# A change to a kernel

A Trainium2 kernel in raw Bass. Each change is traced through the code before it is run; then its result is given, and at the end why.

## The inputs

From the reference program:

~~~python
kernel_name = 'mk_flamingo_gated_d2_seqx_r4_b6da94'
~~~

The reference program's inputs, by name, type and shape:

~~~text
x: float32 [4, 512, 512]
ctx_2048: float32 [4, 512, 512]
mask_BxSxS2_ff0: float32 [4, 512, 512]
g_xattn: float32 [2]
g_ffn: float32 [2]
L0_ffn_w_r: float32 [512]
L0_ffn_b_r: float32 []
L0_ffn_w1: float32 [512, 2048]
L0_ffn_b1: float32 [2048]
L0_ffn_w2: float32 [2048, 512]
L0_ffn_b2: float32 [512]
L1_xattn_wq: float32 [512, 512]
L1_xattn_bq: float32 [512]
L1_xattn_wk: float32 [512, 512]
L1_xattn_bk: float32 [512]
L1_xattn_wv: float32 [512, 512]
L1_xattn_bv: float32 [512]
L1_xattn_wo: float32 [512, 512]
L1_xattn_bo: float32 [512]
L1_ffn_W1: float32 [2048, 512]
L1_ffn_W2: float32 [512, 2048]
~~~

## The kernel

This version passes the check below. Parts that the changes do not touch are left out, as marked.

~~~python
from contextlib import ExitStack
import concourse.bass as bass
from concourse import mybir
F32 = mybir.dt.float32
BF16 = mybir.dt.bfloat16
I32 = mybir.dt.int32
I16 = mybir.dt.int16
F32R = mybir.dt.float32r
FP8 = mybir.dt.float8e4
ALU = mybir.AluOpType
ACT = mybir.ActivationFunctionType
AX = mybir.AxisListType
P = 128
# ... lines 14 to 17 left out
ROUND = 1.5 * 2.0 ** 23
LOW = 2.0 ** 14
TURN = ROUND + LOW
# ... lines 21 to 23 left out
def rows(ap, b):
    return ap[b].rearrange("(t p) c -> p t c", p=P)
class Link:
    def __init__(self, eng, semaphore, per, b):
        self.eng, self.sem, self.per, self.b, self.count = eng, semaphore, per, b, 0
# ... lines 29 to 34 left out
def layer_norm_stats(dve, link, src, stats):
    for t in range(src.shape[1]):
        dve.bn_stats(stats[:, t, :], src[:, t, :]).then_inc(link.sem, 1)
        link.count += 1
# ... lines 39 to 60 left out
):
    with ExitStack() as ctx:
        sh = Shared()
        C = x.shape[2]
# ... lines 65 to 80 left out
def layer0(nc, sh, x, ctx_in, g_xattn, g_ffn, w_r, b_r, w1, b1, w2, b2, wq, wk, wv, wo, x_mid):
    B, S, C = x.shape
    DF = w1.shape[1]
    T = S // P
    CT_ = C // P
# ... lines 86 to 93 left out
    with ExitStack() as ctx:
# ... lines 95 to 101 left out
        def sem(name):
            return ctx.enter_context(nc.semaphore(name))
        K = 1024
        xn = sb("xn", [P, T, C])
# ... lines 106 to 125 left out
        stats = sb("stats", [P, T, 6])
# ... lines 127 to 163 left out
        x_loaded = sem("x_loaded")
# ... lines 165 to 173 left out
        ctxT_psum = sem("ctxT_psum")
# ... lines 175 to 205 left out
        with nc.Block() as block:
# ... lines 207 to 262 left out
            def _(act):
# ... lines 264 to 268 left out
                act.dma_start(b1_col[:, :], b1.rearrange("(f p) -> p f", p=P),
                              allow_slow_non_contiguous=True).then_inc(consts_loaded, 16)
# ... lines 271 to 454 left out
            def _(dve):
# ... lines 456 to 528 left out
                def whole_weights():
                    link = Link(dve, chain_w, 0, 0)
                    dve.wait_ge(xsel_psum, 4 * B)
                    for i in range(2):
# ... lines 533 to 538 left out
                        for t in range(CT_):
                            dve.tensor_scalar(w[:, t, :], w[:, t, :], sh.w_inv[:, i, t:t + 1], ROUND,
                                              ALU.mult, ALU.add).then_inc(link.sem, 1)
# ... lines 542 to 544 left out
                def feed_forward(b, more):
# ... lines 546 to 554 left out
                    for j in range(JT):
                        dve.wait_ge(osel_psum, b * JT + j + 1)
                        dve.tensor_tensor(osel[:, j, :], psum[j][:, :], b2_row[:, :], ALU.add).then_inc(osel_ready, 1)
# ... lines 558 to 561 left out
                    for t in range(T):
                        dve.wait_ge(ffn_psum, b * T + t + 1)
                        dve.scalar_tensor_tensor(xres[:, b, t, :], psum[4 + t][:, :], gate_f0, xres[:, b, t, :],
                                                 ALU.mult, ALU.add).then_inc(x2_ready, 1)
                dve.memset(primer[:, 0:1], 0.0).then_inc(x1_ready, 1)
                link = Link(dve, chain_a, CHAIN_A, 0)
                dve.wait_ge(x_loaded, 16)
# ... lines 569 to 580 left out
def layer1(nc, sh, x_mid, ctx_in, mask, bq, bk, bv, bo, bw1, bw2, out):
    B, S, C = x_mid.shape
    DF = bw1.shape[0]
    T = S // P
    CT_ = C // P
    FT = DF // P
    FQ = DF // 512
    HEADS = 16
    HD = C // HEADS
    HPG = P // HD
    GROUPS = HEADS // HPG
# ... lines 592 to 597 left out
    v_dram = nc.dram_tensor("v_dram", (B, S, C), F32, kind="Internal").ap()
    with ExitStack() as ctx:
# ... lines 600 to 606 left out
        def sem(name):
            return ctx.enter_context(nc.semaphore(name))
# ... lines 609 to 620 left out
        bq_col = sb("bq_col", [P, CT_])
        bk_col = sb("bk_col", [P, CT_])
# ... lines 623 to 631 left out
        bw_inv = sb("bw_inv", [P, 2])
# ... lines 633 to 635 left out
        xn = sb("xn2", [P, T, C])
        stats = sb("stats2", [P, T, 6])
# ... lines 638 to 642 left out
        rstd_q = sb("rstd_q", [P, T])
        shift_q = sb("shift_q", [P, T])
        scale_q = sb("scale_q", [P, T])
        inv_q = sb("inv_q", [P, T])
        held = sb("held", [P, 16])
        amax = sb("amax", [P, T])
        scale = sb("scale", [P, T])
# ... lines 650 to 657 left out
        vv = sb("vv", [P, T, C])
# ... lines 659 to 665 left out
        x_in = at("x_in2", [P, T, C], F32, x_at)
# ... lines 667 to 680 left out
        q_hi = at("q_hi", [P, CT_, S], F32R, xres_at)
# ... lines 682 to 687 stand in the diff
        bias_cols_loaded = sem("bias_cols_loaded")
# ... lines 689 to 700 left out
        bw_inv_ready = sem("bw_inv_ready")
        bw_rounded = sem("bw_rounded")
        bw_clipped = sem("bw_clipped")
        bwT_psum = sem("bwT_psum")
        bwT_ready = [sem("bwT_ready_even"), sem("bwT_ready_odd")]
        xq_loaded = sem("xq_loaded")
        c_loaded = sem("c_loaded2")
        ctxT_psum = sem("ctxT_psum2")
        ctxT_hi_ready = sem("ctxT_hi_ready2")
        ctxT_lo_ready = sem("ctxT_lo_ready2")
        k_psum = sem("k_psum")
        k_hi_ready = sem("k_hi_ready")
        k_lo_ready = sem("k_lo_ready")
        k_saved = sem("k_saved")
        v_psum = sem("v_psum")
        v_ready = sem("v_ready")
        v_saved = sem("v_saved")
        rstd_q_ready = sem("rstd_q_ready")
        xnq_ready = sem("xnq_ready")
        inv_q_ready = sem("inv_q_ready")
        xnq_rounded = sem("xnq_rounded")
        sx_ready = sem("sx_ready")
        sxrow_psum = sem("sxrow_psum")
        sxrow_ready = sem("sxrow_ready")
        q_psum = sem("q_psum")
        q_scaled = sem("q_scaled")
        q_hi_ready = sem("q_hi_ready")
        q_lo_ready = sem("q_lo_ready")
        q_saved = sem("q_saved")
        x_loaded = sem("x_loaded2")
        m_loaded = sem("m_loaded")
        vv_loaded = sem("vv_loaded")
        k4_loaded = [sem(f"k4_loaded_{g}") for g in range(GROUPS)]
        q4_loaded = [sem(f"q4_loaded_{g}") for g in range(GROUPS)]
        chain2 = sem("chain2")
        qx_ready = sem("qx_ready")
        qxT_psum = sem("qxT_psum")
# ... lines 738 to 765 left out
        HG = 2 * GROUPS
        UH = UNITS // HG
        GU = UNITS // GROUPS
# ... lines 769 to 788 left out
        with nc.Block() as block:
            @block.gpsimd
            def _(pool):
                def save_keys(b):
                    pool.wait_ge(k_hi_ready, b * CT_ + CT_)
                    pool.wait_ge(k_lo_ready, b * CT_ + CT_)
                    for i, part in enumerate((k_hi, k_lo)):
                        pool.dma_start(k_dram[b, i].rearrange("(c p) s -> p c s", p=P),
                                       part[:, :, :].bitcast(F32)).then_inc(k_saved, 16)
                def save_values(b):
                    pool.wait_ge(v_ready, b * T + T)
                    pool.dma_start(rows(v_dram, b), v_out[b][:, :, :]).then_inc(v_saved, 16)
                def save_queries(b):
                    pool.wait_ge(q_hi_ready, b * CT_ + CT_)
                    pool.wait_ge(q_lo_ready, b * CT_ + CT_)
                    for i, part in enumerate((q_hi, q_lo)):
                        pool.dma_start(q_dram[b, i].rearrange("(c p) s -> p c s", p=P),
# ... lines 806 to 813 stand in the diff
                        pool.tensor_tensor(xres[:, t, :], xres[:, t, :], xn[:, t, :], ALU.add).then_inc(x3_ready, 1)
# ... lines 815 to 817 left out
            def _(sp):
# ... lines 819 to 825 stand in the diff
                                     k_dram[b, part, P * g:P * (g + 1), :].rearrange("(r d) s -> d r s", d=HD)
                                     ).then_inc(k4_loaded[g], 16)
                def load_queries(b, g):
                    for i, part in enumerate((0, 0, 1, 1)):
                        sp.dma_start(q4[HD * i:HD * (i + 1), HPG * g:HPG * (g + 1), :].bitcast(F32),
# ... lines 831 to 878 stand in the diff
                        sp.dma_start(x_in[:, :, :], rows(x_mid, b + 1)).then_inc(x_loaded, 16)
                        for g in range(GROUPS):
                            sp.wait_ge(score_psum, b * UNITS + GU * (g + 1))
                            sp.wait_ge(k_saved, 32 * (b + 2))
                            sp.wait_ge(q_saved, 32 * (b + 2))
                            load_keys(b + 1, g)
                            load_queries(b + 1, g)
                        sp.wait_ge(masked_ready, (b + 1) * UNITS)
                        sp.dma_start(m_in[:, :, :], rows(mask, b + 1)).then_inc(m_loaded, 16)
                        sp.wait_ge(av_psum, (b + 1) * HG)
                        sp.wait_ge(v_saved, 16 * (b + 2))
                        sp.dma_start(vv[:, :, :], rows(v_dram, b + 1)).then_inc(vv_loaded, 16)
                    sp.wait_ge(x_done, b * T + T + 1)
                    sp.dma_start(rows(out, b), xres[:, :, :]).then_inc(out_stored, 16)
                sp.wait_ge(out_stored, 16 * B + 1)
            @block.scalar
            def _(act):
# ... lines 896 to 899 left out
                def turned_context(b, tiles):
                    for c in tiles:
                        act.wait_ge(ctxT_psum, b * CT_ + c + 1)
                        act.copy(ctxT[b % 2][0][:, c, :], psum[CONTEXT_BANKS[c]][:, :]).then_inc(ctxT_hi_ready, 1)
                def magnitude(i, k):
                    n = 4 * i + k
                    act.wait_ge(bw_loaded[i][k], 16)
                    if n >= 2:
# ... lines 908 to 920 stand in the diff
                def key_highs(b, tiles):
                    for c in tiles:
                        act.wait_ge(k_psum, b * CT_ + c + 1)
                        if b and c == 0:
                            act.wait_ge(k_saved, 32 * b)
                        act.activation(k_hi[:, c, :], psum[c % 2][:, :], ACT.Identity,
                                       bias=bk_col[:, c:c + 1]).then_inc(k_hi_ready, 1)
# ... lines 928 to 939 stand in the diff
                        act.wait_ge(qxT_psum, 2 * n + i + 1)
                        act.activation(qxT[:, 2 * i:2 * i + 2, :], psum_i[banks[i]][:, :], ACT.Identity,
                                       bias=low_col[:, 0:1]).then_inc(qxT_ready, 1)
                def query_scales(b):
                    act.wait_ge(sxrow_psum, b + 1)
                    act.copy(sx_row[:, :], psum[7][:, :]).then_inc(sxrow_ready, 1)
                def query_highs(b):
                    for c in range(CT_):
                        act.wait_ge(q_scaled, b * CT_ + c + 1)
# ... lines 949 to 973 stand in the diff
                        u = s - LAG
                        if 0 <= u < UNITS and u % 2 == 1:
                            hg, r, nt = unit(u)
# ... lines 977 to 981 left out
                        if s < UNITS:
# ... lines 983 to 988 left out
                            act.activation(probs[:, u % 4, :], psum[u % SCORE_BANKS][:, :], ACT.Exp, scale=-1.0,
# ... lines 990 to 995 left out
                def hidden(b, t):
                    for f in range(FQ):
# ... lines 998 to 1000 left out
                        act.activation(hact[:, t % 3, 512 * f:512 * f + 512], psum[2 + f][:, :], ACT.Silu,
                                       scale=h_unit[:, t:t + 1]).then_inc(h_ready, 1)
                def round_hidden(b, t):
                    act.wait_ge(h_inv_ready, b + 1)
                    act.activation(hact[:, t % 3, :], hact[:, t % 3, :], ACT.Identity, scale=h_inv[:, t:t + 1],
                                   bias=turn_col[:, 0:1]).then_inc(h_rounding, 1)
                def hidden_turned(b, t, banks):
                    for i in banks:
                        act.wait_ge(hqT_psum, (b * T + t) * 2 + i + 1)
                        act.activation(hqT[:, t % 2, 8 * i:8 * i + 8, :], psum_i[i][:, :], ACT.Identity,
# ... lines 1011 to 1029 left out
                turned_context(0, range(CT_))
                act.wait_ge(linear_psum, 4 * CT_ + 1)
                act.copy(swo_row[:, :], psum[7][:, :]).then_inc(swo_ready, 1)
# ... lines 1033 to 1038 stand in the diff
                    batch(b)
            @block.tensor
            def _(pe):
# ... lines 1042 to 1046 left out
                def context(b, tiles):
                    pe.wait_ge(c_loaded, b * 16 + 16)
                    for c in tiles:
# ... lines 1050 to 1054 left out
                        mm.then_inc(ctxT_psum, 1)
                def keys(b, tiles):
                    for o in tiles:
                        if o >= 2:
                            pe.wait_ge(k_lo_ready, b * CT_ + o - 1)
                        for c in range(CT_):
                            if o == 0:
                                pe.wait_ge(ctxT_lo_ready, b * CT_ + c + 1)
                            mm = three(psum[o % 2][:, :], [p[:, c, o * P:(o + 1) * P] for p in wkT],
                                       [p[:, c, :] for p in ctxT[b % 2]], c == 0, c == CT_ - 1)
                        mm.then_inc(k_psum, 1)
# ... lines 1066 to 1074 left out
                def turn_rows(rounded, banks=(0, 1)):
                    for c in range(CT_):
                        for t in range(T):
                            mm = pe.transpose(psum_b[banks[c // 2]][:, (c % 2) * C + t * P:(c % 2) * C + (t + 1) * P],
                                              low_halves(rounded[:, t, c * P:(c + 1) * P]), ident_b[:, :])
                        if c % 2:
# ... lines 1081 to 1093 stand in the diff
                        if o >= 2:
# ... lines 1095 to 1098 left out
                        mm.then_inc(q_psum, 1)
# ... lines 1100 to 1107 stand in the diff
                        if n >= 3:
                            pe.wait_ge(bwT_ready[(n - 3) % 2], 4 * i + (n - 3) // 2 + 1)
                        for j in range(8):
                            if i == 0:
                                o = (j % 4) * C + (2 * half + j // 4) * P
                            else:
                                o = (8 * half + j) * P
# ... lines 1115 to 1138 stand in the diff
                    pe.matmul(psum[u % SCORE_BANKS][:, :], q4[:, h, nt * P:(nt + 1) * P], k4[:, h, :],
# ... lines 1140 to 1264 left out
                for i, (w, ready) in enumerate(((wk_in, wqT_ready), (wv_in, woT_ready))):
                    for c in range(CT_):
                        pe.wait_ge(ready, c + 1)
# ... lines 1268 to 1275 left out
                mm.then_inc(linear_psum, 1)
# ... lines 1277 to 1282 stand in the diff
                    batch(b)
            @block.vector
            def _(dve):
# ... lines 1286 to 1288 left out
                dve.memset(turn_col[:, :], TURN).then_inc(chain1, 1)
                dve.memset(low_col[:, :], -LOW).then_inc(chain1, 1)
                dve.tensor_scalar(swq_col[:, :], sh.w_scale[:, 0, :], Q_SCALE, None, ALU.mult).then_inc(chain1, 1)
# ... lines 1292 to 1303 left out
                def bw_unit(link, i):
                    dve.wait_ge(bw_sum_psum, i + 1)
                    link(dve.tensor_reduce(bw_sum[:, i:i + 1], psum[7][:, 0:4], AX.X, ALU.add))
# ... lines 1307 to 1318 stand in the diff
                def key_low(b, c):
                    dve.wait_ge(k_hi_ready, b * CT_ + c + 1)
                    dve.scalar_tensor_tensor(k_lo[:, c, :], psum[c % 2][:, :], bk_col[:, c:c + 1],
                                             k_hi[:, c, :].bitcast(F32), ALU.add, ALU.subtract).then_inc(k_lo_ready, 1)
                def biased_value(b, t):
                    if t == 0:
                        if 1 <= b <= 2:
                            dve.wait_ge(v_saved, 16 * b)
# ... lines 1327 to 1345 stand in the diff
                    dve.reciprocal(inv_q[:, :], scale_q[:, :]).then_inc(inv_q_ready, 1)
                    dve.memset(held[:, 9:10], 0.0).then_inc(sx_ready, 1)
                def scaled_queries(b):
                    dve.wait_ge(sxrow_ready, b + 1)
                    if b:
                        dve.wait_ge(q_saved, 32 * b)
                    for c in range(CT_):
                        dve.wait_ge(q_psum, b * CT_ + c + 1)
                        dve.scalar_tensor_tensor(q_raw[:, c, :], psum[(2, 3, 0, 1)[c]][:, :], swq_col[:, c:c + 1], sx_row[:, :],
                                                 ALU.mult, ALU.mult).then_inc(q_scaled, 1)
                def query_lows(b):
                    for c in range(CT_):
                        dve.wait_ge(q_hi_ready, b * CT_ + c + 1)
# ... lines 1359 to 1386 stand in the diff
                                          ALU.add).then_inc(qx_ready, 1)
                def mask_score(b, u):
# ... lines 1389 to 1394 left out
                    dve.tensor_tensor_reduce(bank[:, :], bank[:, :], m_in[:, nt, :], -1.0, LOWEST,
                                             ALU.add, ALU.min, neg_max[:, u:u + 1]).then_inc(masked_ready, 1)
# ... lines 1397 to 1400 left out
                def attend(b, link):
                    for s in range(STEPS):
                        if SCORE_BANKS <= s < UNITS:
                            mask_score(b, s)
                        if 8 <= s < 8 + T:
                            t = s - 8
                            dve.wait_ge(out_stored, b * 16 + 1)
                            if t == 0:
                                dve.wait_ge(x_loaded, b * 16 + 16)
                                dve.wait_ge(q_saved, 32 * B)
                            dve.scalar_tensor_tensor(xres[:, t, :], bo_row[:, :], gate_x1, x_in[:, t, :],
                                                     ALU.mult, ALU.add).then_inc(x_used, 1)
                        u = s - LAG
                        if 0 <= u < UNITS and u % 2 == 0:
# ... lines 1415 to 1428 left out
                        if hg is not None:
                            g, n0 = hg // 2, 2 * (hg % 2)
                            link.wait()
                            if hg == 0:
                                dve.wait_ge(v_saved, 16 * B)
                            dve.wait_ge(o_psum, b * HG + hg + 1)
                            dve.tensor_tensor(
                                xn[:, n0:n0 + 2, g * P:(g + 1) * P].rearrange("p t (r d) -> p t r d", r=HPG),
                                psum[6 + hg % 2][:, HALF:2 * HALF].rearrange("p (t r d) -> p t r d", t=2, r=HPG),
                                prob_inv[:, n0:n0 + 2, g * HPG:(g + 1) * HPG].unsqueeze(3).broadcast_to([P, 2, HPG, HD]),
                                ALU.mult).then_inc(o_ready, 1)
                def hidden_scales(b, t, link):
                    if t == 0:
                        for f in range(FQ):
                            dve.wait_ge(h_ready, b * T * FQ + f + 1)
                            dve.tensor_reduce(h_part[:, f:f + 1], hact[:, 0, 512 * f:512 * f + 512], AX.X, ALU.max,
                                              apply_absolute_value=True).then_inc(link.sem, 1)
                            link.count += 1
                        link.wait()
                        link(dve.tensor_reduce(h_amax[:, 0:1], h_part[:, :], AX.X, ALU.max))
                    else:
                        dve.wait_ge(h_ready, (b * T + t + 1) * FQ)
                        link(dve.tensor_reduce(h_amax[:, t:t + 1], hact[:, t % 3, :], AX.X, ALU.max,
                                               apply_absolute_value=True))
                    link(dve.tensor_scalar(h_scale[:, t:t + 1], h_amax[:, t:t + 1], BIT_EPS, 1.0 / QMAX,
                                           ALU.max, ALU.mult))
# ... lines 1455 to 1459 left out
                def round_hidden(t):
                    dve.tensor_scalar(hact[:, t % 3, :], hact[:, t % 3, :], h_inv[:, t:t + 1], TURN,
                                      ALU.mult, ALU.add).then_inc(hq_ready, 1)
# ... lines 1463 to 1465 left out
                def hidden_turned(b, t):
                    dve.wait_ge(hqT_psum, (b * T + t) * 2 + 2)
                    dve.tensor_scalar(hqT[:, t % 2, 8:16, :], psum_i[1][:, :], -LOW, None, ALU.add).then_inc(hqT_dve_ready, 1)
                def residual(b, t):
                    dve.wait_ge(down_psum, b * T + t + 1)
                    dve.scalar_tensor_tensor(xres[:, t, :], psum[6 + t % 2][:, :], gscale[:, t:t + 1], xres[:, t, :],
                                             ALU.mult, ALU.add).then_inc(x_done, 1)
                def batch(b):
                    more = b + 1 < B
# ... lines 1475 to 1482 left out
                    def residual_stats(t):
                        dve.wait_ge(x3_ready, b * T + t + 1)
                        dve.bn_stats(stats[:, t, :], xres[:, t, :]).then_inc(link.sem, 1)
                        link.count += 1
                    for t in range(T):
                        dve.wait_ge(out_psum, b * T + t + 1)
                        dve.scalar_tensor_tensor(xn[:, t, :], psum[(2, 3, 0, 1)[t]][:, :], gscale[:, t:t + 1], swo_row[:, :],
                                                 ALU.mult, ALU.mult).then_inc(out_scaled, 1)
# ... lines 1491 to 1495 left out
                    for t in range(T):
                        dve.tensor_scalar(xn[:, t, :], xres[:, t, :], mv[:, t, 0:1], rstd[:, t:t + 1],
                                          ALU.subtract, ALU.mult).then_inc(link.sem, 1)
                        link.count += 1
                    link.wait()
                    link(dve.tensor_reduce(amax[:, :], xn[:, :, :], AX.X, ALU.max, apply_absolute_value=True))
                    link(dve.tensor_scalar(scale[:, :], amax[:, :], BIT_EPS, 1.0 / QMAX, ALU.max, ALU.mult))
                    link(dve.reciprocal(inv[:, :], scale[:, :]))
                    link(dve.tensor_scalar(h_unit[:, :], scale[:, :], bw_mean[:, 0:1], None, ALU.mult))
# ... lines 1505 to 1519 left out
                    if more:
                        mask_first_scores(b + 1)
                    residual(b, 3)
                    assert link.count == CHAIN2, link.count
# ... lines 1524 to 1535 stand in the diff
                    project(setup_link, b)
# ... lines 1537 to 1542 left out
def kernel(**inputs):
# ... lines 1544 to 1555 left out
    x_mid = nc.dram_tensor("x_mid_dram", shape, _mybir.dt.float32, kind="Internal").ap()
    out = nc.dram_tensor("out_0_dram", shape, _mybir.dt.float32, kind="ExternalOutput").ap()
    gated_decoder(nc, *args, x_mid, out)
    r = _run(nc, [arrays], core_ids=[0])
    return r.results[0]["out_0_dram"]
~~~

## The check

Each version is built for the chip and then run in the instruction-level simulator with its race detector on. The run must end, and the outputs must be finite and agree with the reference within bounds. A version can fail by a data race, a semaphore race, a deadlock, NaN or inf, wrong values, a read of memory that it has not written, or a refusal by the build. The simulator fills memory that was never written with NaN and refuses most reads of bytes that still belong to an earlier tile.

## Change 1, to the kernel above

~~~diff
--- before.py
+++ after.py
@@ -682,6 +682,7 @@
         q_lo = at("q_lo", [P, CT_, S], F32R, probs_at)
         q_raw = at("q_raw", [P, CT_, S], F32, probs_at)
         v_out = [m_in, m_in, m_in, xn]
+        x_rows = [xn, vv]
         BWC = FT * C // 4
         bw_in = at("bw_in", [P, 4, BWC], F32, k4_at)
         magnitudes = [at(f"magnitudes{k}", [P, BWC], BF16, bw2T_at + 4 * K * k) for k in range(2)]
@@ -806,8 +807,8 @@
                                        part[:, :, :].bitcast(F32)).then_inc(q_saved, 16)
                 for b in range(B):
                     save_keys(b)
+                    save_queries(b)
                     save_values(b)
-                    save_queries(b)
                 def batch(b):
                     for t in range(T):
                         pool.wait_ge(out_scaled, b * T + t + 1)
@@ -819,7 +820,7 @@
                 def load_context(b):
                     sp.dma_start(c_in[:, :, :], rows(ctx_in, b)).then_inc(c_loaded, 16)
                 def load_rows(b):
-                    sp.dma_start(xn[:, :, :], rows(x_mid, b)).then_inc(xq_loaded, 16)
+                    sp.dma_start(x_rows[b % 2][:, :, :], rows(x_mid, b)).then_inc(xq_loaded, 16)
                 def load_keys(b, g):
                     for i, part in enumerate((0, 1, 0, 1)):
                         sp.dma_start(k4[HD * i:HD * (i + 1), HPG * g:HPG * (g + 1), :].bitcast(F32),
@@ -831,48 +832,50 @@
                                      q_dram[b, part, P * g:P * (g + 1), :].rearrange("(r d) s -> d r s", d=HD)
                                      ).then_inc(q4_loaded[g], 16)
                 load_context(0)
+                load_rows(0)
+                sp.dma_start(bq_col[:, :], bq.rearrange("(c p) -> p c", p=P),
+                             allow_slow_non_contiguous=True).then_inc(bias_cols_loaded, 16)
+                sp.dma_start(bk_col[:, :], bk.rearrange("(c p) -> p c", p=P),
+                             allow_slow_non_contiguous=True).then_inc(bias_cols_loaded, 16)
                 for k in range(4):
                     sp.dma_start(bw_in[:, k, :].rearrange("p (t c) -> p t c", t=FT // 4),
                                  bw1[BWC // C * P * k:BWC // C * P * (k + 1), :].rearrange("(t p) c -> p t c", p=P)
                                  ).then_inc(bw_loaded[0][k], 16)
-                    if k == 0:
-                        load_rows(0)
-                        sp.dma_start(bq_col[:, :], bq.rearrange("(c p) -> p c", p=P),
-                                     allow_slow_non_contiguous=True).then_inc(bias_cols_loaded, 16)
-                        sp.dma_start(bk_col[:, :], bk.rearrange("(c p) -> p c", p=P),
-                                     allow_slow_non_contiguous=True).then_inc(bias_cols_loaded, 16)
+                    if k == 1:
+                        sp.wait_ge(ctxT_psum, CT_)
+                        load_context(1)
+                        load_rows(1)
                 sp.dma_start(bv_row[:, :], bv.partition_broadcast(P)).then_inc(bias_rows_loaded, 16)
                 sp.dma_start(bo_row[:, :], bo.partition_broadcast(P)).then_inc(bias_rows_loaded, 16)
-                sp.wait_ge(ctxT_psum, CT_)
-                load_context(1)
                 sp.wait_ge(sh.x2_stored, 16 * B)
                 sp.wait_ge(qxT_psum, 2)
-                load_rows(1)
+                load_rows(2)
                 sp.wait_ge(ctxT_psum, 2 * CT_)
                 load_context(2)
                 sp.wait_ge(qxT_psum, 4)
-                load_rows(2)
+                load_rows(3)
+                sp.wait_ge(ctxT_psum, 3 * CT_)
+                load_context(3)
                 for k in range(4):
                     sp.wait_ge(bwT_psum, 2 * k + 2)
                     sp.dma_start(bw_in[:, k, :], bw2[P * k:P * (k + 1), :]).then_inc(bw_loaded[1][k], 16)
-                sp.wait_ge(ctxT_psum, 3 * CT_)
-                load_context(3)
-                sp.wait_ge(qxT_psum, 6)
-                load_rows(3)
                 sp.wait_ge(v_saved, 3 * 16)
                 sp.dma_start(m_in[:, :, :], rows(mask, 0)).then_inc(m_loaded, 16)
+                sp.wait_ge(qxT_psum, 8)
                 sp.dma_start(vv[:, :, :], rows(v_dram, 0)).then_inc(vv_loaded, 16)
                 sp.wait_ge(k_saved, 32)
                 sp.wait_ge(q_saved, 32)
+                load_queries(0, 0)
+                load_queries(0, 1)
+                sp.wait_ge(ctxT_psum, 4 * CT_)
+                sp.dma_start(x_in[:, :, :], rows(x_mid, 0)).then_inc(x_loaded, 16)
                 sp.wait_ge(bwT_psum, 16)
-                for g in range(GROUPS):
-                    load_keys(0, g)
-                    if g < 2:
-                        load_queries(0, g)
+                load_keys(0, 0)
+                load_keys(0, 1)
                 sp.wait_ge(v_psum, B * T)
                 for g in range(2, GROUPS):
+                    load_keys(0, g)
                     load_queries(0, g)
-                sp.dma_start(x_in[:, :, :], rows(x_mid, 0)).then_inc(x_loaded, 16)
                 for b in range(B):
                     if b + 1 < B:
                         sp.wait_ge(x_used, b * T + T)
@@ -908,13 +911,13 @@
                         act.wait_ge(magnitude_ready, n - 1)
                     act.activation(magnitudes[n % 2][:, :], bw_in[:, k, :], ACT.Abs,
                                    accum_out=bw_part[:, i, k:k + 1]).then_inc(magnitude_ready, 1)
-                def round_chunks(i):
+                def round_chunks(i, tiles):
                     act.wait_ge(bw_inv_ready, i + 1)
-                    for k in range(4):
+                    for k in tiles:
                         act.activation(bw_in[:, k, :], bw_in[:, k, :], ACT.Identity, scale=bw_inv[:, i:i + 1],
                                        bias=turn_col[:, 0:1]).then_inc(bw_rounded, 1)
-                def turned_bw(i):
-                    for n in range(1, 8, 2):
+                def turned_bw(i, tiles):
+                    for n in tiles:
                         act.wait_ge(bwT_psum, 8 * i + n + 1)
                         act.activation(bwT_half(i, n), bwT_bank(i, n), ACT.Identity,
                                        bias=low_col[:, 0:1], saturate=False).then_inc(bwT_ready[1], 1)
@@ -928,12 +931,12 @@
                 def normed_queries(b):
                     act.wait_ge(rstd_q_ready, b + 1)
                     for t in range(T):
-                        act.activation(xn[:, t, :], xn[:, t, :], ACT.Identity, scale=rstd_q[:, t:t + 1],
+                        act.activation(x_rows[b % 2][:, t, :], x_rows[b % 2][:, t, :], ACT.Identity, scale=rstd_q[:, t:t + 1],
                                        bias=shift_q[:, t:t + 1]).then_inc(xnq_ready, 1)
                 def rounded_queries(b):
                     act.wait_ge(inv_q_ready, b + 1)
                     for t in range(T):
-                        act.activation(xn[:, t, :], xn[:, t, :], ACT.Identity, scale=inv_q[:, t:t + 1],
+                        act.activation(x_rows[b % 2][:, t, :], x_rows[b % 2][:, t, :], ACT.Identity, scale=inv_q[:, t:t + 1],
                                        bias=turn_col[:, 0:1]).then_inc(xnq_rounded, 1)
                 def turned_rows(n, banks=(0, 1)):
                     for i in range(2):
@@ -949,25 +952,47 @@
                         act.activation(q_hi[:, c, :], q_raw[:, c, :], ACT.Identity,
                                        bias=bq_col[:, c:c + 1]).then_inc(q_hi_ready, 1)
                 def project(b):
-                    normed_queries(b)
-                    key_highs(b, range(2))
-                    if b == 0:
-                        magnitude(0, 0)
+                    more = b + 1 < B
+                    key_highs(b, range(1))
+                    if b == 2:
+                        turned_bw(0, (1,))
                     rounded_queries(b)
+                    key_highs(b, range(1, 2))
+                    if b == 2:
+                        turned_bw(0, (3, 5))
                     key_highs(b, range(2, 3))
+                    if b == 2:
+                        turned_bw(0, (7,))
                     query_scales(b)
                     turned_rows(b, (2, 3))
+                    if b == 3:
+                        round_chunks(1, (0,))
                     key_highs(b, range(3, CT_))
+                    if b == 3:
+                        round_chunks(1, (1,))
+                    query_highs(b)
+                    if b == 3:
+                        turned_bw(1, (1, 3, 5, 7))
                     if b % 2 == 0:
-                        for k in range(1 if b == 0 else 0, 4):
-                            magnitude(b // 2, k)
-                    query_highs(b)
-                    if b % 2:
-                        turned_bw(b // 2)
-                    if b + 1 < B:
-                        turned_context(b + 1, range(CT_))
+                        magnitude(b // 2, 0)
+                    if b == 1:
+                        round_chunks(0, (0, 1))
+                    if more:
+                        turned_context(b + 1, range(2))
                     if b % 2 == 0:
-                        round_chunks(b // 2)
+                        magnitude(b // 2, 1)
+                    if more:
+                        normed_queries(b + 1)
+                    if b % 2 == 0:
+                        magnitude(b // 2, 2)
+                    if b == 1:
+                        round_chunks(0, (2,))
+                    if more:
+                        turned_context(b + 1, range(2, CT_))
+                    if b % 2 == 0:
+                        magnitude(b // 2, 3)
+                    if b == 1:
+                        round_chunks(0, (3,))
                 def attend(b):
                     act.wait_ge(q_saved, 32 * B)
                     for s in range(STEPS):
@@ -1033,6 +1058,7 @@
                 act.wait_ge(bias_cols_loaded, 32)
                 act.mul(bq_col[:, :], bq_col[:, :], Q_SCALE).then_inc(bq_ready, 1)
                 act.wait_ge(bq_ready, 1)
+                normed_queries(0)
                 for b in range(B):
                     project(b)
                 for b in range(B):
@@ -1081,13 +1107,15 @@
                             mm.then_inc(qxT_psum, 1)
                 def query_rows(b):
                     pe.wait_ge(sx_ready, b + 1)
+                    if b % 2:
+                        pe.wait_ge(bw_inv_ready, b // 2 + 1)
                     for t in range(T):
                         mm = pe.transpose(psum[7][:, t * P:(t + 1) * P], scale_q[:, t:t + 1].to_broadcast([P, P]), ident[:, :])
                     mm.then_inc(sxrow_psum, 1)
                     if b:
                         pe.wait_ge(v_ready, b * T)
                     pe.wait_ge(xnq_rounded, b * T + T)
-                    turn_rows(xn, (2, 3))
+                    turn_rows(x_rows[b % 2], (2, 3))
                 def queries(b):
                     pe.wait_ge(qxT_ready, b * 2 + 2)
                     for o in range(CT_):
@@ -1100,8 +1128,8 @@
                 def bw_sums(i):
                     pe.wait_ge(magnitude_ready, 4 * i + 4)
                     pe.matmul(psum[7][:, 0:4], ones[:, :], bw_part[:, i, :], start=True, stop=True).then_inc(bw_sum_psum, 1)
-                def turn_bw(i):
-                    for n in range(8):
+                def turn_bw(i, tiles):
+                    for n in tiles:
                         k, half = divmod(n, 2)
                         if half == 0:
                             pe.wait_ge(bw_clipped, 4 * i + k + 1)
@@ -1115,24 +1143,33 @@
                             mm = pe.transpose(psum_b[4 + n % 3][:, j * P:(j + 1) * P], low_halves(bw_in[:, k, o:o + P]),
                                               ident_b[:, :])
                         mm.then_inc(bwT_psum, 1)
-                    for ready in bwT_ready:
-                        pe.wait_ge(ready, 4 * i + 4)
                 def project(b):
                     if b:
                         pe.wait_ge(q_scaled, b * CT_)
-                    keys(b, range(3))
+                    keys(b, range(1))
+                    if b % 2:
+                        pe.wait_ge(sxrow_ready, b)
+                        bw_sums(b // 2)
+                    if b == 2:
+                        turn_bw(0, range(3))
+                    keys(b, range(1, 2))
+                    if b == 2:
+                        turn_bw(0, range(3, 6))
+                    keys(b, range(2, 3))
+                    if b == 2:
+                        turn_bw(0, range(6, 8))
                     query_rows(b)
                     keys(b, range(3, CT_))
                     queries(b)
-                    if b % 2:
-                        turn_bw(b // 2)
                     for t in range(T):
                         values(b, t)
+                        if b == 2 and t == 0:
+                            for ready in bwT_ready:
+                                pe.wait_ge(ready, 4)
                         if b + 1 < B:
                             context(b + 1, (t,))
-                    if b % 2 == 0:
-                        pe.wait_ge(sxrow_ready, b + 1)
-                        bw_sums(b // 2)
+                        else:
+                            turn_bw(1, range(3 * t, min(3 * t + 3, 8)))
                 def score(b, u):
                     hg, r, nt = unit(u)
                     h = (hg // 2) * HPG + r
@@ -1277,6 +1314,8 @@
                 pe.wait_ge(swo_ready, 1)
                 for b in range(B):
                     project(b)
+                for ready in bwT_ready:
+                    pe.wait_ge(ready, 8)
                 pe.wait_ge(v_ready, B * T)
                 first_scores(0)
                 for b in range(B):
@@ -1307,12 +1346,16 @@
                     link(dve.tensor_scalar(bw_mean[:, i:i + 1], bw_sum[:, i:i + 1], 1.0 / (DF * C), BIT_EPS,
                                            ALU.mult, ALU.max))
                     dve.reciprocal(bw_inv[:, i:i + 1], bw_mean[:, i:i + 1]).then_inc(bw_inv_ready, 1)
+                    dve.wait_ge(bw_inv_ready, i + 1)
+                def round_chunk(link, i, k):
+                    link(dve.tensor_scalar(bw_in[:, k, :], bw_in[:, k, :], bw_inv[:, i:i + 1], TURN, ALU.mult, ALU.add))
                 def clip_chunk(i, k):
-                    dve.wait_ge(bw_rounded, 4 * i + k + 1)
+                    if i == 0 or k < 2:
+                        dve.wait_ge(bw_rounded, 4 * i + k + 1)
                     dve.tensor_scalar(bw_in[:, k, :], bw_in[:, k, :], TURN + 1.0, TURN - 1.0,
                                       ALU.min, ALU.max).then_inc(bw_clipped, 1)
-                def turned_bw(i):
-                    for n in range(0, 8, 2):
+                def turned_bw(i, tiles):
+                    for n in tiles:
                         dve.wait_ge(bwT_psum, 8 * i + n + 1)
                         dve.tensor_scalar(bwT_half(i, n), bwT_bank(i, n), -LOW, None, ALU.add,
                                           saturate=False).then_inc(bwT_ready[0], 1)
@@ -1327,19 +1370,19 @@
                         if b == 0:
                             dve.wait_ge(bias_rows_loaded, 32)
                         if b == 3:
-                            dve.wait_ge(qxT_psum, 2 * B)
+                            dve.wait_ge(qxT_psum, 2 * B - 2)
                     dve.wait_ge(v_psum, b * T + t + 1)
                     dve.tensor_tensor(v_out[b][:, t, :], psum[2 + t % 2][:, :], bv_row[:, :], ALU.add).then_inc(v_ready, 1)
                 def query_stats(link, b):
                     dve.wait_ge(xq_loaded, 16 * (b + 1))
-                    layer_norm_stats(dve, link, xn, stats)
+                    layer_norm_stats(dve, link, x_rows[b % 2], stats)
                 def query_root(link, b):
                     layer_norm_root(dve, link, stats, mv, var, rstd_q, nr_a, nr_b)
                     dve.scalar_tensor_tensor(shift_q[:, :], mv[:, :, 0], -1.0, rstd_q[:, :],
                                              ALU.mult, ALU.mult).then_inc(rstd_q_ready, 1)
                 def query_scales(link, b):
                     dve.wait_ge(xnq_ready, b * T + T)
-                    link(dve.tensor_reduce(amax[:, :], xn[:, :, :], AX.X, ALU.max, apply_absolute_value=True))
+                    link(dve.tensor_reduce(amax[:, :], x_rows[b % 2][:, :, :], AX.X, ALU.max, apply_absolute_value=True))
                     if b:
                         dve.wait_ge(sxrow_psum, b)
                     link(dve.tensor_scalar(scale_q[:, :], amax[:, :], 1.0 / QMAX, W8_EPS, ALU.mult, ALU.max))
@@ -1359,28 +1402,42 @@
                         dve.scalar_tensor_tensor(q_lo[:, c, :], q_raw[:, c, :], bq_col[:, c:c + 1],
                                                  q_hi[:, c, :].bitcast(F32), ALU.add, ALU.subtract).then_inc(q_lo_ready, 1)
                 def project(link, b):
+                    more = b + 1 < B
                     query_scales(link, b)
-                    for c in range(CT_):
-                        key_low(b, c)
-                        if b % 2 and c < 2:
-                            clip_chunk(b // 2, c)
+                    key_low(b, 0)
+                    if b % 2:
+                        bw_unit(link, b // 2)
+                    if b == 2:
+                        turned_bw(0, (0, 2))
+                    key_low(b, 1)
+                    if b == 2:
+                        turned_bw(0, (4,))
+                    key_low(b, 2)
+                    if b == 2:
+                        turned_bw(0, (6,))
+                    if b == 3:
+                        round_chunk(link, 1, 2)
+                        round_chunk(link, 1, 3)
+                    if more:
+                        query_stats(link, b + 1)
+                    key_low(b, 3)
                     scaled_queries(b)
-                    if b % 2:
-                        clip_chunk(b // 2, 2)
-                        clip_chunk(b // 2, 3)
+                    if b == 3:
+                        clip_chunk(1, 0)
                     query_lows(b)
-                    if b % 2:
-                        turned_bw(b // 2)
+                    if b == 3:
+                        for k in range(1, 4):
+                            clip_chunk(1, k)
                     for t in range(T):
                         biased_value(b, t)
-                        if b + 1 < B:
+                        if more:
                             context_low(b + 1, t)
-                            if t == 2:
-                                query_stats(link, b + 1)
-                    if b % 2 == 0:
-                        bw_unit(link, b // 2)
-                    if b + 1 < B:
-                        query_root(link, b + 1)
+                            if t == 0:
+                                query_root(link, b + 1)
+                            if b == 1:
+                                clip_chunk(0, t)
+                        elif t < 2:
+                            turned_bw(1, (4 * t, 4 * t + 2))
                 def quantize():
                     for t in range(T):
                         dve.tensor_scalar(xn[:, t, :], xn[:, t, :], inv[:, t:t + 1], TURN, ALU.mult,
@@ -1524,12 +1581,12 @@
                 setup_link = Link(dve, chain1, 0, 0)
                 setup_link.count = 3
                 setup_link.wait()
-                query_stats(setup_link, 0)
                 split_lows(0, wkT)
                 split_lows(1, wvT)
-                query_root(setup_link, 0)
                 for c in range(CT_):
                     context_low(0, c)
+                query_stats(setup_link, 0)
+                query_root(setup_link, 0)
                 dve.wait_ge(bias_cols_loaded, 32)
                 dve.wait_ge(bq_ready, 1)
                 for b in range(B):
~~~

### Trace

1. Hunks in order.
 - `x_rows = [xn, vv]` is added: even batches in xn, odd ones in vv.
 - Pool: `save_queries(b)` moves ahead of `save_values(b)` (q_saved, v_saved).
 - SP: `load_rows` targets `x_rows[b % 2]`. Rows 0 and the bias columns go first. `load_context(1)` and `load_rows(1)` move to k == 1, ahead of the x2_stored wait. Rows 2 wait on qxT_psum 2 and rows 3 on 4. The bw2 loads come after context 3. The vv load gains qxT_psum 8. q4 groups 0 and 1 move ahead of bwT_psum 16, x_in moves earlier, and keys 2 and 3 move after v_psum.
 - ACT: `round_chunks` and `turned_bw` take tiles, and `project` is reordered.
 - PE: query_rows waits on bw_inv_ready; the bw_sums call moves and turn_bw is split; the bwT_ready waits move.
 - DVE: `round_chunk` is added, bw_unit moves to odd batches, and stats/root move earlier.

2. Sizes. Four P-wide tiles fill a 512-column bank, so T = CT_ = 4; B = 4. `hact` has FQ = 4 chunks of 512, so BWC = 2048 and bw_in is 4·2048·4 = 32 KiB. vv already exists at [P, T, C], so no space is added.

3. xn and vv reuse. Rows 2 overwrite xn after `sp.wait_ge(qxT_psum, 2)`, both halves of batch 0's turn. Rows 3 overwrite vv after 4. DVE and ACT accesses precede `xnq_rounded`, which PE awaits before turning. `biased_value(3, 0)` writes xn after 2·4 − 2 = 6, when batch 2's rows are turned; batch 3 reads vv. The v_dram load into vv waits for 8. These buffer reuses are ordered.

4. PSUM bank 7. For b = 1, `bw_sums(0)` follows `sxrow_ready` ≥ 1, so ACT has copied batch 0's row. DVE reduces the bank, then raises bw_inv_ready; `query_rows(1)` waits for 1. For b = 3 the values are 3 and 2. `magnitude_ready` reaches 4 and 8 at the ends of ACT projects 0 and 2. No bank-7 overlap remains.

5. Banks 4 to 6, first unit. At b = 2, PE does n = 0..2 after keys(2, 0), which awaited all `ctxT_lo_ready` of batch 2, so context readers are done. n = 3 needs even-ready 1 (DVE n = 0), n = 4 needs odd-ready 1 (ACT n = 1), n = 5 needs even 2, n = 6 odd 2, n = 7 even 3. ACT and DVE issue these between the matching key tiles. Before context(3, 0), PE waits for both ready counts of 4.

6. Second unit, b = 3. Ranges are 0..2, 3..5, 6..7, then `range(9, 8)`, which is empty. n = 3 needs even-ready 5 (DVE, t = 0); n = 7 needs 7, meaning n = 4 at t = 1. DVE's wait for n = 6 follows biased_value(3, 1). PE reaches n = 6 after values(3, 2), and biased_value(3, 0) is already issued by then, so the printed waits form no circle.

7. Rounding. bw_rounded reaches 4 for unit 0, then 5 and 6 from ACT chunks 0 and 1. `clip_chunk` waits for 5 and 6, and chunks 2 and 3 come from DVE through `link`. `dve.wait_ge(bw_inv_ready, i + 1)` covers the reciprocal's use as a scalar. Each chunk has a rounder before its clip.

8. Is there a cycle through SP? Rows 1 need ctxT_psum 4, from context 0 alone. Rows 2 need batch 0's turn. Context 3 needs ctxT_psum 12, reached in project 1. The bw2 loads need bwT_psum up to 8, reached in project 2 before ACT reads the new magnitudes. Everything advances. On Pool, the earlier query save waits only for q_hi and q_lo of the same batch, so later key and query writers are not starved.

9. Does one xq_loaded still identify its DMA? All four loads do `.then_inc(xq_loaded, 16)`, and DVE waits `16 * (b + 1)`. Formerly rows 1 were issued after qxT_psum 2, which implied that DVE had seen rows 0. Now rows 1 wait only for `sp.wait_ge(ctxT_psum, CT_)`. PE reaches that after `c_loaded`, with no dependence on xq_loaded. Rows 0 and rows 1 can therefore be in flight together when DVE waits for 16.

10. The same check on later trips. Rows 2 are issued at qxT_psum 2, from PE's query_rows(0). DVE's `query_stats(link, 1)`, which waits for 32, comes later in project 0 and does not gate that turn. So rows 1 and 2 overlap too. Rows 3 at qxT_psum 4 can overlap rows 2 likewise.

11. Does the queue close it? The Trainium skill's DMA page says completion is not FIFO per issuing engine. It also says that with two DMAs in flight on one semaphore, a wait for 16·(k+1) can pass early on the later DMA's increments. Nothing printed separates the semaphores. The wait for 16 can be met by mixed increments of rows 0 and 1. The neighbouring in-flight loads use separate semaphores, `bw_loaded[i][k]` and `k4_loaded[g]`.

12. A counterpoint: SP's `v_saved` wait for 48 could also see saves 2 and 3 overlap, before the change as well as after it. That weakens certainty about what the detector flags on one queue, but gives the new SP loads no ordering.

13. x_mid. `load_rows(1)` now precedes `sp.wait_ge(sh.x2_stored, 16 * B)`. Whether batch 1's store is otherwise complete lies in left-out layer 0 lines. The finding stays open.

14. q4 groups 0 and 1 now load before bwT_psum 16, after qxT_psum 8, while keys(3, 3) and queries(3) may still run. What q4 overlays is left out, so no fault is asserted. x_in now follows ctxT_psum 16; its overlay is also hidden.

15. Weighing: the arithmetic and the waits across engines hold, and no deadlock appears. The fault that printed lines support is the shared xq_loaded with overlapping loads, met at the first rows wait. The x_mid read and the q4 overlay are possible data races resting on unseen lines. The forecast is a semaphore race, with real room for a pass if the queue is taken as ordered.

Verdict before the run: it fails with a semaphore race (chance of passing: 40 in 100).

### Result

The version failed with a semaphore race.

~~~text
SemaphoreRace: DVE (I-9865) waits for semaphore $175 xq_loaded >= 16, which can be met by SP (I-3101) (incremented it to 16) and also by SP (I-3108) (incremented it to 32): on hardware the wait may pass after either.
~~~

## Trying a fix

Step 9 found it: DVE's wait for 16 on $175 `xq_loaded` races with SP's increment to 32. Alternating semaphores suffice, since `qxT_psum` orders same-parity reloads. Moving `save_queries(b)` forward likewise leaves SP's `v_saved` 48 open to save 3, so Pool must await earlier value saves.

~~~diff
--- before.py
+++ after.py
@@ -705,5 +705,5 @@
         bwT_psum = sem("bwT_psum")
         bwT_ready = [sem("bwT_ready_even"), sem("bwT_ready_odd")]
-        xq_loaded = sem("xq_loaded")
+        xq_loaded = [sem("xq_loaded_even"), sem("xq_loaded_odd")]
         c_loaded = sem("c_loaded2")
         ctxT_psum = sem("ctxT_psum2")
@@ -799,4 +799,6 @@
                 def save_values(b):
                     pool.wait_ge(v_ready, b * T + T)
+                    if b:
+                        pool.wait_ge(v_saved, 16 * b)
                     pool.dma_start(rows(v_dram, b), v_out[b][:, :, :]).then_inc(v_saved, 16)
                 def save_queries(b):
@@ -821,5 +823,5 @@
                     sp.dma_start(c_in[:, :, :], rows(ctx_in, b)).then_inc(c_loaded, 16)
                 def load_rows(b):
-                    sp.dma_start(x_rows[b % 2][:, :, :], rows(x_mid, b)).then_inc(xq_loaded, 16)
+                    sp.dma_start(x_rows[b % 2][:, :, :], rows(x_mid, b)).then_inc(xq_loaded[b % 2], 16)
                 def load_keys(b, g):
                     for i, part in enumerate((0, 1, 0, 1)):
@@ -1375,5 +1377,5 @@
                     dve.tensor_tensor(v_out[b][:, t, :], psum[2 + t % 2][:, :], bv_row[:, :], ALU.add).then_inc(v_ready, 1)
                 def query_stats(link, b):
-                    dve.wait_ge(xq_loaded, 16 * (b + 1))
+                    dve.wait_ge(xq_loaded[b % 2], 16 * (b // 2 + 1))
                     layer_norm_stats(dve, link, x_rows[b % 2], stats)
                 def query_root(link, b):
~~~

Rows 2 start after `qxT_psum` 2, hence after DVE's wait for rows 0; rows 3 follow rows 1 likewise through 4. The DVE counts become 16, 16, 32, 32. Pool's wait puts each value save after the previous one's increments and depends on no later work, so it adds no cycle. One more semaphore is needed. The early `x_mid` read and the `q4` overlay rest on left-out lines and could still fail, but a pass is more likely. Chance of passing: 72 in 100.

The patched version passed the check.

The run confirms that the split of `xq_loaded` and the `v_saved` wait pass together; the patched version was not run on a chip. The split of `xq_loaded` cures the reported fault. The `v_saved` hunk answers no message and was not tested alone. "Pool must await" is too strong: a semaphore per batch would also do. Pool's wait gives up the overlap of value saves 2 and 3. For b = 1 and 2 it is redundant, as DVE waits there already.

## Why change 1 failed

The deciding rule is in the Trainium skill's DMA page: up to 16 engines finish independently, so increments from two loads in flight can together make up 16. Before the change, `load_rows(1)` stood behind `qxT_psum` 2, which comes after DVE's first wait. That page reports stale partitions observed on trn2 in such a case, so `bn_stats` may read parts of xn on a chip before they land.

The trace in hindsight. The forecast was right. Steps 9 and 11 decided it. Step 1's "stats/root move earlier" holds for batches 1 to 3 only: for batch 0 both move later, behind `split_lows` and `context_low`.

Step 10's overlaps of rows 1 with 2 and of rows 2 with 3 recount correctly, but the message shows only rows 0 with rows 1, the pair of step 9. Step 12's doubt is sound for the failing version: no printed wait requires save 2 to be complete before save 3 is issued, so 48 could be a mixture. Its words "before the change as well as after it" are not borne out. The version before the change passed, and there Pool issued `save_queries(2)` after `save_values(2)`, and DVE awaited the full `q_saved` count of 96 before batch 3's values. In the patched version Pool waits for `v_saved` 48 before it issues save 3, so that doubt is gone. Its effect in the failing version was not run alone.

Steps 13 and 14 rested on left-out lines. The patched version leaves those loads where the change put them and passed, which speaks for them, in the simulator only.

To carry over. When a change issues a DMA load earlier to prefetch into a second buffer, check whether the removed wait also kept two loads from being in flight on one semaphore; if so, a wait that counts only one of them can pass early. A semaphore for each in-flight buffer removes that, as does a wait for the full count of both loads, or an order that issues the second load only after the first one's wait has passed or its increments have landed.
